# A change to a kernel

A Trainium2 kernel in raw Bass. Each change is traced through the code before it is run; then its result is given, and at the end why.

## The inputs

The reference program's inputs, by name, type and shape:

~~~text
x: float32 [64, 32, 256]
itok_B_1_198: int32 [64]
itok_B_0_7: int32 [64]
itok_B_0_6: int32 [64]
itok_B_0_15: int32 [64]
L0_cond_weights: float32 [200, 32, 32]
L0_attn_Wq: float32 [2048, 256]
L0_attn_Wk: float32 [2048, 256]
L0_attn_Wv: float32 [2048, 256]
L0_attn_Wg: float32 [2048, 256]
L0_attn_Wo: float32 [256, 2048]
L0_attn_Ws1: float32 [16, 256]
L0_attn_Ws2: float32 [1024, 16]
L0_attn_bs2: float32 [1024]
L0_attn_g_norm_weight: float32 [128]
L0_cond2_Wg: float32 [256, 1024]
L0_cond2_Wu: float32 [256, 1024]
L0_cond2_Wd: float32 [1024, 256]
L0_cond2_Ag: float32 [8, 256, 16]
L0_cond2_Bg: float32 [8, 16, 1024]
L0_cond2_Au: float32 [8, 256, 16]
L0_cond2_Bu: float32 [8, 16, 1024]
L0_cond2_Ad: float32 [8, 1024, 16]
L0_cond2_Bd: float32 [8, 16, 256]
L0_ffn_w1: float32 [682, 256]
L0_ffn_w3: float32 [682, 256]
L0_ffn_w2: float32 [256, 682]
L1_cond_W: float32 [256, 256]
L1_cond_A: float32 [8, 16, 256]
L1_cond_Bm: float32 [8, 256, 16]
L1_cond_scalings: float32 [8]
L1_attn_W_qkv: float32 [256, 768]
L1_attn_b_qkv: float32 [768]
L1_attn_W_dense: float32 [256, 256]
L1_attn_b_dense: float32 [256]
L1_cond2_W: float32 [16, 256, 256]
L1_cond2_b: float32 [16, 256]
L1_ffn_w_gate_up: float32 [1408, 256]
L1_ffn_w_down: float32 [256, 704]
~~~

## The kernel

This version passes the check below. Parts that the changes do not touch are left out, as marked.

~~~python
from contextlib import ExitStack
import concourse.bass as bass
from concourse import mybir
from concourse.bass import ds
F32 = mybir.dt.float32
F32R = mybir.dt.float32r
BF16 = mybir.dt.bfloat16
I32 = mybir.dt.int32
ALU = mybir.AluOpType
ACT = mybir.ActivationFunctionType
AX = mybir.AxisListType
P = 128
B, T, D = 64, 32, 256
BPG = P // T
G = B // BPG
KD = D // P
# ... lines 17 to 31 left out
def attention0(nc, k, xres, x, cond, wcond, w_slices, wo, ws1, ws2b, gnorm, rope_cos, rope_sin, maskA, mask01):
    with ExitStack() as ctx:
        sb, psum, sem = k.tools(ctx)
        ident = k.ident
        NW = -(-wcond.shape[0] // P)
        TW = T * T
        PART = KD * 4 * QW // PARTS
# ... lines 39 to 42 left out
        w_hi = sb("w_hi", [P, 2, KD * 4 * QW], F32R)
        w_lo = sb("w_lo", [P, 2, KD * 4 * QW], F32R)
# ... lines 45 to 52 left out
        idx_i = sb("idx_i", [P, B], I32)
        idx_f = sb("idx_f", [P, NW, B])
        hot = sb("hot", [P, NW, B])
# ... lines 56 to 67 left out
        th = sb("th", [P, QW])
# ... lines 69 to 73 left out
        am = sb("am", [P, QW])
# ... lines 75 to 100 left out
        last = wcond.shape[0] - P
# ... lines 102 to 114 left out
        table_in, idx_in, idx_cast, idx_cut, hot_set = [sem(n) for n in "table_in idx_in idx_cast idx_cut hot_set".split()]
# ... lines 116 to 125 left out
        w_in = sem("w_in")
# ... lines 127 to 143 left out
        g_tanh, g_silu = sem("g_tanh"), sem("g_silu")
        y_mm, y_add = sem("y_mm"), sem("y_add")
# ... lines 146 to 180 left out
            def split(n):
                slot, cols = n // G % 2, ds(n % G * SLICE, SLICE)
                pool.wait_ge(w_first, n - G + PARTS + 1)
                pool.tensor_tensor(w_lo[:, slot, cols], w_raw[:, n % RING, :], w_hi[:, slot, cols].bitcast(F32),
                                   ALU.subtract).then_inc(w_second, 1)
# ... lines 186 to 201 left out
            def step(i, nxt, more):
                if nxt:
                    rotate_q(i + 1)
                pool.wait_ge(ok_exp, i + 1)
                pool.tensor_tensor(exz[:, :], ex[:, :], enz[:, :], ALU.mult).then_inc(p_z, 1)
                if nxt:
                    rotate_k(i + 1)
                if more:
                    split(i + LEAD)
                norm(i)
# ... lines 212 to 401 left out
            def split(n):
                slot, cols = n // G % 2, ds(n % G * SLICE, SLICE)
                act.activation(w_hi[:, slot, cols], w_raw[:, n % RING, :], ACT.Copy).then_inc(w_first, 1)
# ... lines 405 to 517 left out
            def y_out(i):
                dve.wait_ge(y_mm, i + 1)
                xr = xres[:, ds(i % G, 1), :].rearrange("p a d -> p (a d)")
                dve.tensor_tensor(xr, OE[:, 0:D], xr, ALU.add).then_inc(y_add, 1)
# ... lines 522 to 587 left out
def mlp0(nc, k, xres, raw, following, idx, wg, wu, wd, ag, au, ad, bg, bu, bd, w1, w3, w2):
    F = wg.shape[2]
    FC = F // P
    W = 512
    RG = W // P
    NS = B * T // W
    BS = W // T
    H = w1.shape[2]
    HC = -(-H // P)
    hw = [min(P, H - m * P) for m in range(HC)]
# ... lines 598 to 600 left out
        sb, psum, sem = k.tools(ctx)
        def split(name, shape):
            return sb(name + "_hi", shape, F32R), sb(name + "_lo", shape, F32R)
# ... lines 604 to 610 left out
        ones = sb("ones", [P, P])
        idx_i, idx_f = sb("idx2_i", [P, B], I32), sb("idx2_f", [P, B])
        hot = sb("hot2", [P, B])
        x_st = sb("x_st2", [P, RG, D])
        xT = split("xT2", [P, KD, W])
# ... lines 616 to 618 left out
        th = sb("th2", [P, 2, W])
# ... lines 620 to 630 left out
        following_in, ad_mm, h_last, f_last, ug_mask = [
            sem("m0_" + n) for n in "following_in ad_mm h_last f_last ug_mask".split()]
        w_in = [sem(f"m0_w_in{n}") for n in range(6)]
# ... lines 634 to 690 left out
            def step(i, nxt=True):
                for m in range(FC - 1):
                    h_low(pool, i * FC + m + 1, m, slice(0, P), h_first, h_second)
                    if isinstance(i, int) and i == 0 and m == 0:
                        low(pool, len(pieces) - 1, w_late)
                if nxt:
                    u_low(i + 1)
                for m in range(HC - 2):
                    h_low(pool, i * HC + m + 1, m, slice(0, hw[m]), f_first, f_second)
# ... lines 700 to 820 left out
            def xT_out(i):
                act.wait_ge(xT_tr, i + 1)
                for c in range(KD):
                    m = act.activation(xT[0][:, c, :], bank[c][:, :], ACT.Copy)
                m.then_inc(xT_first, 1)
# ... lines 826 to 875 left out
            def x_out(i):
                dve.tensor_copy(x_st[:, :, :], xres[:, ds(i * RG, RG), :]).then_inc(x_copy, 1)
# ... lines 878 to 990 left out
def weights1(sb, raw, idx, wc, aa, bm, scal, wqkv, bqkv, wden, bden, cneg, rcos, rsin):
# ... lines 992 to 997 left out
    idx_i = sb("idx3_i", [P, B], I32)[:, :]
    to = [idx_i, take(KD, D), take(KD, P), take(D), take(1), take(KD, 3 * D), take(3 * D), take(KD, D), take(D, rows=1),
          take(T), take(4), take(4)]
    of = [idx.partition_broadcast(P), wc, aa, bm, scal, wqkv, bqkv.partition_broadcast(P), wden, bden.unsqueeze(0),
          cneg, rcos, rsin]
    return to, list(zip(to, of))
def attention1(nc, k, xres, here, last):
    idx_i, wc_s, aa_s, bm_s, scal_s, wqkv_s, bqkv_s, wden_s, bden_s, cneg_s, rcos_s, rsin_s = here
    HD, NH = 16, 16
    with ExitStack() as ctx:
        sb, psum, sem = k.tools(ctx)
        ones = sb("ones3", [1, P])
        idx_f, hot = sb("idx3_f", [P, B]), sb("hot3", [P, B])
        x_st, xT, am_, cT = sb("x_st3", [P, D]), sb("xT3", [P, KD, P]), sb("am3", [P, P]), sb("cT3", [P, KD, P])
        qk = sb("qk3", [P, 2 * NH, 32])
        r1, r2 = sb("r1", [P, 2 * NH, 4]), sb("r2", [P, 2 * NH, 4])
# ... lines 1014 to 1023 left out
        O = psum("O3", [P, 512])
        (following_in, ones_set, idx_cast, hot_set, x_copy, xT_tr, xT_ev, a_mm, a_mask, c_mm, cT_ev, qk_mm, v_mm, qk_add,
         v_add, r_cos, r_sin, r_sum, qT_tr, kT_tr, qT_ev, kT_ev, s_mm, s_cut, s_max, s_sub, s_exp, s_sum, s_rec, e_tr,
         o_mm, o_nrm, oT_tr, oT_ev, y_mm, y_add, pads) = [sem("a1_" + n) for n in (
# ... lines 1028 to 1036 stand in the diff
            return [t[:, ds(r, 1), :].rearrange("p a c -> p (a c)") if len(t.shape) == 3 else t[:, ds(r, 1)] for t in w], n
        block = ctx.enter_context(nc.Block())
        @block.sync
        def _(sp):
            for to, of in last.loads[:2]:
                sp.dma_start(to, of).then_inc(w_in, 16)
# ... lines 1043 to 1048 stand in the diff
            pool.memset(qk[:, :, :], 0.0).then_inc(pads, 1)
            def front(g):
                pool.wait_ge(qk_add, g + 1)
                rot = qk[:, :, 0:4]
                swapped = rot.rearrange("p h (s d) -> p h s d", s=2)[:, :, ::-1, :]
                cos = rcos_s[:, :].unsqueeze(1).to_broadcast([P, 2 * NH, 4])
                sin = rsin_s[:, :].rearrange("p (s d) -> p s d", s=2).unsqueeze(1).to_broadcast([P, 2 * NH, 2, 2])
                pool.tensor_tensor(r1[:, :, :], rot, cos, ALU.mult).then_inc(r_cos, 1)
                pool.tensor_tensor(r2[:, :, :].rearrange("p h (s d) -> p h s d", s=2), swapped, sin, ALU.mult).then_inc(r_sin, 1)
                pool.wait_ge(r_cos, g + 1)
                pool.wait_ge(r_sin, g + 1)
# ... lines 1060 to 1065 stand in the diff
            def turn_x(g):
                pe.wait_ge(x_copy, g + 1)
                pe.wait_ge(v_add, g)
                for c in range(KD):
                    m = pe.transpose(A[:, c * P:(c + 1) * P], x_st[:, c * P:(c + 1) * P], k.ident[:, :])
                m.then_inc(xT_tr, 1)
# ... lines 1072 to 1080 left out
            def condition(g):
                pe.wait_ge(a_mask, g + 1)
                for oc in range(KD):
                    cols = slice(oc * P, (oc + 1) * P)
# ... lines 1085 to 1098 left out
            def turn_qk(g, then=True):
                pe.wait_ge(r_sum, g + 1)
                for n, (bank, done) in enumerate(((QK, qT_tr), (KT, kT_tr))):
                    if n == 1:
                        pe.wait_ge(kT_ev, g)
                    for a in range(4):
# ... lines 1105 to 1108 left out
                        src = qk[:, n * NH + 4 * a:n * NH + 4 * a + 4, :].rearrange("p h d -> p (h d)")
                        m = pe.transpose(bank[:, a * P:(a + 1) * P], src, k.ident[:, :])
                    m.then_inc(done, 1)
            def score(a, r, b):
                rows, cols = slice(32 * r, 32 * r + HD), slice(b * T, (b + 1) * T)
# ... lines 1114 to 1177 left out
        def _(act):
            def x_out(g):
                act.activation(x_st[:, :], xres[:, ds(g, 1), :].rearrange("p a d -> p (a d)"), ACT.Copy).then_inc(x_copy, 1)
            def xT_out(g):
                act.wait_ge(xT_tr, g + 1)
                act.activation(xT[:, :, :].rearrange("p c r -> p (c r)"), A[:, 0:D], ACT.Copy).then_inc(xT_ev, 1)
            def c_out(g):
                act.wait_ge(c_mm, g + 1)
                act.activation(cT[:, :, :].rearrange("p c r -> p (c r)"), A[:, 0:D], ACT.Copy).then_inc(cT_ev, 1)
            def qk_out(g):
                for t_, bank, tr, ev in ((qT, QK, qT_tr, qT_ev), (kT, KT, kT_tr, kT_ev)):
                    act.wait_ge(tr, g + 1)
                    act.wait_ge(s_mm, g)
                    act.activation(t_[:, :, :].rearrange("p c r -> p (c r)"), bank[:, :], ACT.Copy).then_inc(ev, 1)
            def soft(g):
                act.wait_ge(s_sub, g + 1)
                act.activation(ex[:, :, :], sh[:, :, :], ACT.Exp, scale=HD ** -0.5).then_inc(s_exp, 1)
# ... lines 1195 to 1205 stand in the diff
                soft(g)
                if far:
                    xT_out(g + 2)
# ... lines 1209 to 1216 stand in the diff
            c_out(0)
            qk_out(0)
# ... lines 1219 to 1233 stand in the diff
            dve.wait_ge(pads, 1)
            dve.tensor_copy(idx_f[:, :], idx_i[:, :]).then_inc(idx_cast, 1)
            dve.wait_ge(idx_cast, 1)
            dve.tensor_scalar(hot[:, :], idx_f[:, :], k.pcol[:, 0:1], scal_s[:, 0:1], ALU.is_equal, ALU.mult).then_inc(hot_set, 1)
            dve.wait_ge(hot_set, 1)
# ... lines 1239 to 1250 left out
            def cut(g):
# ... lines 1252 to 1264 left out
            def total(g):
                dve.tensor_reduce(sm[:, :], ex[:, :, :], AX.X, ALU.add).then_inc(s_sum, 1)
                dve.wait_ge(s_sum, g + 1)
                dve.reciprocal(rs[:, :].rearrange("p (a b) -> p b a", b=4), sm[:, :].rearrange("p (b a) -> p b a", b=4)).then_inc(s_rec, 1)
            def o_out(g):
                dve.wait_ge(o_mm, g + 1)
                dve.wait_ge(s_rec, g + 1)
                dve.tensor_tensor(heads(o[:, :]), heads(O[:, 0:D]), rs[:, :].unsqueeze(2).to_broadcast([P, NH, HD]),
                                  ALU.mult).then_inc(o_nrm, 1)
            def y_out(g):
                dve.wait_ge(y_mm, g + 1)
# ... lines 1276 to 1282 stand in the diff
                dve.tensor_scalar(sc, am, 1.0 / QMAX, QEPS, ALU.mult, ALU.max).then_inc(wq_scale, 1)
# ... lines 1284 to 1294 stand in the diff
                cut(g)
                soft(g)
# ... lines 1297 to 1317 left out
            step(G - 1, nxt=False, far=False, prep=True)
            o_out(G - 1)
            y_out(G - 1)
# ... lines 1321 to 1626 stand in the diff
    with ExitStack() as whole:
        made = []
        def tools(ctx):
            def sb(name, shape, dt=F32):
                return ctx.enter_context(nc.sbuf_tensor(name, shape, dt))
            def psum(name, shape, dt=F32):
                return ctx.enter_context(nc.psum_tensor(name, shape, dt))
            def sem(name):
                made.append(nc.alloc_semaphore(name=name))
                return made[-1]
# ... lines 1637 to 1643 left out
        sb, _, sem = tools(whole)
        k.ident = sb("ident", [P, P])
        k.pcol = sb("pcol", [P, 1])
        k.prow = sb("prow", [P, 1])
        xres = sb("xres", [P, G, D])
        first = sem("first")
        with nc.Block() as block:
            @block.sync
            def _(sp):
                sp.dma_start(k.ident[:, :], a["identity"]).then_inc(first, 16)
                sp.dma_start(k.pcol[:, :], a["pcol"]).then_inc(first, 16)
                sp.dma_start(k.prow[:, :], a["prow"]).then_inc(first, 16)
                sp.wait_ge(first, 48)
# ... lines 1657 to 1659 left out
        here1, loads1 = weights1(sb, raw, *[a[n] for n in ATT1])
        mlp0(nc, k, xres, raw, loads1, *[a[n] for n in MLP0])
# ... lines 1662 to 1672 stand in the diff
        return a.reshape(a.shape[0] // n, n, a.shape[1]).transpose(1, 0, 2)
    def ranks(a):
        return rows(a.transpose(1, 0, 2).reshape(a.shape[1], P))
# ... lines 1676 to 1685 left out
    return {
# ... lines 1687 to 1697 left out
        "wc": rows(i["L1_cond_W"].T), "aa": rows(i["L1_cond_A"].reshape(P, D).T),
        "bm": i["L1_cond_Bm"].transpose(0, 2, 1).reshape(P, D), "scal": np.repeat(i["L1_cond_scalings"], 16).reshape(P, 1),
# ... lines 1700 to 1706 stand in the diff
    import numpy as np
    def rotary(width):
        inv = 1.0 / np.float32(10000.0) ** (np.arange(0, width, 2, dtype=np.float32) / width)
        angle = np.arange(T, dtype=np.float32)[:, None] * inv[None].astype(np.float32)
        c, s = np.cos(angle), np.sin(angle)
        return np.tile(np.concatenate([c, c], 1), (BPG, 1)), np.tile(np.concatenate([-s, s], 1), (BPG, 1))
    j, t = np.arange(P)[:, None], np.arange(P)[None]
    seen = ((j // T == t // T) & (j <= t)).astype(np.float32)
    cos0, sin0 = rotary(DK)
    cos1, sin1 = rotary(4)
# ... lines 1717 to 1722 stand in the diff
        "cneg": np.tile(later, (BPG, 1)), "rcos1": cos1, "rsin1": sin1,
    }
# ... lines 1725 to 1738 left out
~~~

## The check

Each version is built for the chip and then run in the instruction-level simulator with its race detector on. The run must end, and the outputs must be finite and agree with the reference within bounds. A version can fail by a data race, a semaphore race, a deadlock, NaN or inf, wrong values, a read of memory that it has not written, or a refusal by the build. The simulator fills memory that was never written with NaN and refuses most reads of bytes that still belong to an earlier tile. The race detector takes semaphore waits and drains, with what follows from them, as order. Queue order serves between TensorE's matmuls and transposes, except in the row-tile case below; on another engine it does not order a compute instruction's write after an earlier compute instruction's read, whatever the distance. It also counts as data races, when nothing orders them, two engines on one PSUM bank and 32-partition quadrant, reads included; two matmuls from different row tiles of one tiling mode into one bank and quadrant; and two Pool instructions in which different Q7 cores both read or both write the same 16 partitions, the cores being counted from each operand's start partition. A wait on an engine's compute instruction covers its earlier compute instructions. Most reads of SBUF or PSUM bytes last written under another tensor's name are refused, padding included.

## Change 1, to the kernel above

~~~diff
--- before.py
+++ after.py
@@ -1028,9 +1028,10 @@
             "following_in ones_set idx_cast hot_set x_copy xT_tr xT_ev a_mm a_mask c_mm cT_ev qk_mm v_mm qk_add "
             "v_add r_cos r_sin r_sum qT_tr kT_tr qT_ev kT_ev s_mm s_cut s_max s_sub s_exp s_sum s_rec e_tr "
             "o_mm o_nrm oT_tr oT_ev y_mm y_add pads").split()]
-        w_in, wq_abs, wq_scale, wq_rec, wq_mul, wq_clip, wq_rnd, wq_int = [sem("a1_" + n) for n in (
-            "w_in wq_abs wq_scale wq_rec wq_mul wq_clip wq_rnd wq_int").split()]
-        PREP = G - 2 - last.R1
+        w_in, wq_abs, wq_scale, wq_rec, wq_rnd, wq_int = [sem("a1_" + n) for n in (
+            "w_in wq_abs wq_scale wq_rec wq_rnd wq_int").split()]
+        PREP = G - last.R2 - last.R1
+        e_hot, e_bias, idx4_cast = sem("a1_e_hot"), sem("a1_e_bias"), sem("a1_idx4_cast")
         def chunk(g):
             n = g - PREP
             w, r = (last.w1, n) if not isinstance(g, int) or n < last.R1 else (last.w2, n - last.R1)
@@ -1043,6 +1044,9 @@
             for to, of in last.loads[2:]:
                 sp.dma_start(to, of).then_inc(following_in, 16)
             sp.wait_ge(following_in, 16 * (len(last.loads) - 2))
+            for g in range(last.AHEAD):
+                last.gather(sp, g, following_in)
+            sp.wait_ge(following_in, 16 * (len(last.loads) - 2 + last.AHEAD * BPG))
         @block.gpsimd
         def _(pool):
             pool.memset(ones[:, :], 1.0).then_inc(ones_set, 1)
@@ -1060,6 +1064,17 @@
                 pool.tensor_tensor(rot, r1[:, :, :], r2[:, :, :], ALU.add).then_inc(r_sum, 1)
             with pool.Fori(0, G) as g:
                 front(g)
+            pool.wait_ge(following_in, 16 * (len(last.loads) - 2))
+            pool.tensor_copy(last.idx_f[:, :], last.idx_i[:, :]).then_inc(idx4_cast, 1)
+            pool.wait_ge(idx4_cast, 1)
+            pool.tensor_scalar(last.hot[:, :], last.idx_f[:, :], last.slot[:, 0:1], None, ALU.is_equal).then_inc(e_hot, 1)
+            pool.tensor_copy(last.be_s[:, :], last.be_raw[:, :]).then_inc(e_bias, 1)
+            pool.wait_ge(e_hot, 1)
+            pool.tensor_copy(last.hot_t[:, :, :], last.hot[:, :].unsqueeze(2).to_broadcast([last.BR, B, T])).then_inc(e_hot, 1)
+            low = slice(last.LOW, last.BR)
+            pool.wait_ge(e_hot, 2)
+            pool.wait_ge(e_bias, 1)
+            pool.tensor_tensor(last.be_s[low, :], last.be_raw[low, :], last.be_s[low, :].bitcast(F32), ALU.subtract).then_inc(e_bias, 1)
         @block.tensor
         def _(pe):
             pe.wait_ge(ones_set, 1)
@@ -1195,11 +1210,7 @@
             def oT_out(g):
                 act.wait_ge(oT_tr, g + 1)
                 act.activation(oT[:, :, :].rearrange("p c r -> p (c r)"), O[:, 0:D], ACT.Copy).then_inc(oT_ev, 1)
-            def rounded(g):
-                (w, _, _, _, q), n = chunk(g)
-                act.wait_ge(wq_rnd, n + 1)
-                act.activation(q, w, ACT.Copy, bias=-RND).then_inc(wq_int, 1)
-            def step(g, prev=True, far=True, farther=True, prep=False):
+            def step(g, prev=True, far=True, farther=True):
                 c_out(g + 1)
                 if prev:
                     oT_out(g - 1)
@@ -1209,8 +1220,6 @@
                 qk_out(g + 1)
                 if farther:
                     x_out(g + 3)
-                if prep:
-                    rounded(g)
             x_out(0)
             xT_out(0)
             x_out(1)
@@ -1219,15 +1228,12 @@
             xT_out(1)
             x_out(2)
             step(0, prev=False)
-            with act.Fori(1, PREP) as g:
+            with act.Fori(1, G - 3) as g:
                 step(g)
-            with act.Fori(PREP, G - 3) as g:
-                step(g, prep=True)
-            step(G - 3, farther=False, prep=True)
-            step(G - 2, far=False, farther=False, prep=True)
+            step(G - 3, farther=False)
+            step(G - 2, far=False, farther=False)
             oT_out(G - 2)
             soft(G - 1)
-            rounded(G - 1)
             oT_out(G - 1)
         @block.vector
         def _(dve):
@@ -1276,7 +1282,7 @@
                 xr = xres[:, ds(g, 1), :].rearrange("p a d -> p (a d)")
                 dve.tensor_tensor(xr, O[:, 0:D], xr, ALU.add).then_inc(y_add, 1)
             def rounding(g):
-                (w, am, sc, rc, _), n = chunk(g)
+                (w, am, sc, rc), n = chunk(g)
                 dve.wait_ge(w_in, 32)
                 dve.tensor_reduce(am, w, AX.X, ALU.max, apply_absolute_value=True).then_inc(wq_abs, 1)
                 dve.wait_ge(wq_abs, n + 1)
@@ -1284,11 +1290,10 @@
                 dve.wait_ge(wq_scale, n + 1)
                 dve.reciprocal(rc, sc).then_inc(wq_rec, 1)
                 dve.wait_ge(wq_rec, n + 1)
-                dve.tensor_tensor(w, w, rc.to_broadcast([P, int(w.shape[1])]), ALU.mult).then_inc(wq_mul, 1)
-                dve.wait_ge(wq_mul, n + 1)
-                dve.tensor_scalar(w, w, QMAX, -QMAX, ALU.min, ALU.max).then_inc(wq_clip, 1)
-                dve.wait_ge(wq_clip, n + 1)
-                dve.tensor_scalar(w, w, RND, None, ALU.add).then_inc(wq_rnd, 1)
+                dve.tensor_scalar(w, w, rc, RND, ALU.mult, ALU.add).then_inc(wq_rnd, 1)
+                if not isinstance(g, int) or n < last.R1:
+                    dve.wait_ge(wq_rnd, n + 1)
+                    dve.tensor_scalar(w, w, -RND, sc, ALU.add, ALU.mult).then_inc(wq_int, 1)
             def step(g, prev=True, nxt=True, far=True, prep=False):
                 if prev:
                     o_out(g - 1)
@@ -1321,306 +1326,309 @@
 QMAX, QEPS = 127.0, 1e-8
 RND = 12582912.0
 class Last:
-    def __init__(self, sb, idx, we, be, w1, w2):
-        NE, self.R1, self.R2 = be.shape[0], w1.shape[0] // P, w2.shape[0] // P
-        I1 = w2.shape[1]
-        self.idx_i, self.be_s, self.we_s = sb("idx4_i", [NE, B], I32), sb("be_s", [NE, D]), sb("we_s", [P, NE, KD, D])
-        self.w1 = (sb("w1r", [P, self.R1, D]), sb("am1", [P, self.R1]), sb("sc1", [P, self.R1]), sb("rc1", [P, self.R1]),
-                   sb("w1q", [P, self.R1, D], BF16))
-        self.w2 = (sb("w2r", [P, self.R2, I1]), sb("am2", [P, self.R2]), sb("sc2", [P, self.R2]), sb("rc2", [P, self.R2]),
-                   sb("w2q", [P, self.R2, I1], BF16))
+    AHEAD = 8
+    def __init__(self, sb, idx, we, be, slot, w1, w2):
+        self.we, self.NE = we, we.shape[0]
+        self.BR, self.LOW = be.shape[0], 2 * self.NE
+        self.R1, self.R2, self.I1 = w1.shape[0] // P, w2.shape[0] // P, w2.shape[1]
+        self.idx_i, self.idx_f = sb("idx4_i", [self.BR, B], I32), sb("idx4_f", [self.BR, B])
+        self.slot, self.hot = sb("slot4", [self.BR, 1]), sb("hot4", [self.BR, B])
+        self.hot_t = sb("hot4_t", [self.BR, B, T], F32R)
+        self.be_raw, self.be_s = sb("be_raw", [self.BR, D]), sb("be_s", [self.BR, D], F32R)
+        self.ring = sb("we_ring", [P, self.AHEAD, BPG, KD, D])
+        self.w1 = (sb("w1r", [P, self.R1, D]), sb("am1", [P, self.R1]), sb("sc1", [P, self.R1]), sb("rc1", [P, self.R1]))
+        self.w2 = (sb("w2r", [P, self.R2, self.I1]), sb("am2", [P, self.R2]), sb("sc2", [P, self.R2]), sb("rc2", [P, self.R2]))
         self.loads = [(self.w1[0][:, :, :], w1.rearrange("(c p) d -> p c d", p=P)),
                       (self.w2[0][:, :, :], w2.rearrange("(c p) d -> p c d", p=P)),
-                      (self.idx_i[:, :], idx.partition_broadcast(NE)), (self.be_s[:, :], be), (self.we_s[:, :, :, :], we)]
-def mlp1(nc, k, xres, out, last, be, w1):
-    NE = be.shape[0]
-    I1 = w1.shape[0] // 2
-    R1 = w1.shape[0] // P
-    R2 = last.R2
+                      (self.idx_i[:, :], idx.partition_broadcast(self.BR)), (self.be_raw[:, :], be), (self.slot[:, :], slot)]
+    def gather(self, sp, g, done):
+        for b in range(BPG):
+            e = sp.value_load(self.idx_i[0:1, g * BPG + b:g * BPG + b + 1], min_val=0, max_val=self.NE - 1)
+            sp.dma_start(self.ring[:, g % self.AHEAD, b, :, :],
+                         self.we[ds(e, 1), :, :, :].rearrange("e p c d -> (e p) c d")).then_inc(done, 16)
+def mlp1(nc, k, xres, out, last):
+    I1, R1, R2, AHEAD = last.I1, last.R1, last.R2, last.AHEAD
     HC = -(-I1 // P)
     hw = [min(P, I1 - m * P) for m in range(HC)]
+    W1 = R1 * P
+    NB = -(-W1 // 512)
     with ExitStack() as ctx:
         sb, psum, sem = k.tools(ctx)
-        idx_i, be_s, we_s = last.idx_i, last.be_s, last.we_s
-        (_, _, sc1, _, w1q), (_, _, sc2, _, w2q) = last.w1, last.w2
-        w1qT, w2qT = sb("w1qT", [P, KD, R1 * P], BF16), sb("w2qT", [P, HC, D], BF16)
-        dg = sb("dg", [P, R1 + R2, P])
-        ones = sb("ones4", [P, P])
-        sw1, sw2 = sb("sw1", [P, R1 * P]), sb("sw2", [P, D])
-        idb = sb("idb", [P, P], BF16)
-        idx_f, hot = sb("idx4_f", [NE, B]), sb("hot4", [NE, B])
-        x_st, xTm = sb("x_st4", [P, D]), sb("xTm", [P, BPG, KD, P])
-        hot_st = sb("hot_st", [NE, BPG, T])
-        y_s = sb("y4", [P, 2, D])
-        yq = sb("yq", [P, D], BF16)
-        yqT = sb("yqT", [P, KD, P], BF16)
+        be_s, hot_t, ring = last.be_s, last.hot_t, last.ring
+        (w1r, _, _, _), (w2r, _, sc2, _) = last.w1, last.w2
+        w1_hi, w1_lo = sb("w1_hi", [P, KD, W1], F32R), sb("w1_lo", [P, KD, W1], F32R)
+        w2qT = sb("w2qT", [P, HC, D], BF16)
+        dg, ones, sw2 = sb("dg4", [P, R2, P]), sb("ones4", [P, P]), sb("sw2", [P, D])
+        xT = sb("xT4", [P, 2, KD, P])
+        ys, yqT = sb("y4", [P, 2, D]), sb("yqT", [P, 2, KD, P], F32R)
         row = sb("row4", [P, 4, 8])
-        gu = sb("gu", [P, R1 * P])
-        th, hh, hr = sb("th4", [P, I1]), sb("hh4", [P, I1]), sb("hr4", [P, I1])
-        hq, hqT = sb("hq4", [P, I1], BF16), sb("hqT4", [P, HC, P], BF16)
+        th, hh, hr = sb("th4", [P, I1]), sb("hh4", [P, I1]), sb("hr4", [P, 2, HC * P])
+        hqT = sb("hqT4", [P, 2, HC, P], BF16)
         xo = sb("xo4", [P, 2, D])
-        XT, Y, YT, GU, HT, DN = (psum("XT4", [P, 512]), psum("Y4", [P, 512]), psum("YT4", [P, 1024], BF16),
-                                 psum("GU4", [P, 1536]), psum("HT4", [P, 1024], BF16), psum("DN4", [P, 512]))
-        (wq_tr, dg_set, dg_mm, dg_ev, ones_set, z_set, idx_cast,
-         hot_set, hot_copy, x_copy, xT_tr, xT_ev, y_mm, y_ev, y_abs, y_sc, y_rec, y_clip, y_int, y_tr, yT_ev, gu_mm,
-         gu_ev, sxh, g_tanh, g_t, h_mul, h_abs, sxx, h_sc, h_sc2, h_rec, h_rs, h_rnd, h_clip, h_int, h_tr, hT_ev, d_mm, d_ev, x_add, st) = [
-            sem("m1_" + n) for n in (
-            "wq_tr dg_set dg_mm dg_ev ones_set z_set idx_cast "
-            "hot_set hot_copy x_copy xT_tr xT_ev y_mm y_ev y_abs y_sc y_rec y_clip y_int y_tr yT_ev gu_mm "
-            "gu_ev sxh g_tanh g_t h_mul h_abs sxx h_sc h_sc2 h_rec h_rs h_rnd h_clip h_int h_tr hT_ev d_mm d_ev x_add st").split()]
-        st2 = [st, sem("m1_st_odd")]
-        wq_ev = [sem("m1_wq_ev_even"), sem("m1_wq_ev_odd")]
-        turns = []
-        for c in range(KD):
-            for r0 in range(0, R1, 8):
-                r1 = min(r0 + 8, R1)
-                turns.append(([w1q[:, r, c * P:(c + 1) * P] for r in range(r0, r1)], P, w1qT[:, c, r0 * P:r1 * P]))
-        for r in range(R2):
-            turns.append(([w2q[:, r, m * P:(m + 1) * P] for m in range(HC - 1)], P, w2qT[:, 0:HC - 1, r * P:(r + 1) * P]))
-        turns.append(([w2q[:, r, (HC - 1) * P:I1] for r in range(R2)], hw[-1], w2qT[0:hw[-1], HC - 1, :]))
-        DG = 4
-        diags = [(n, min(n + DG, R1)) for n in range(0, R1, DG)] + [(R1, R1 + R2)]
-        def turned(n):
-            sources, w, to = turns[n]
-            of = [YT, HT][n % 2][0:w, 0:len(sources) * P]
-            return to, of.rearrange("p (m c) -> p m c", c=P) if len(to.shape) == 3 else of
+        XY, Y, GU, HT, DN = (psum("XY4", [P, 512]), psum("Y4", [P, 512]), psum("GU4", [P, NB * 512]), psum("HT4", [P, 1024]),
+                             psum("DN4", [P, 512]))
+        (pads, w_tr, w_hi, w_lo, w2_tr, w2_first, w2_second, dg_set, dg_mm, dg_ev, more_in, xT_tr, xT_ev, y_mm, y_abs, y_sc, y_rec, y_rnd,
+         y_sq, y_tr, yT_ev, gu_mm, g_tanh, h_gate, h_mul, h_abs, h_top, h_rec, h_fac, h_rnd, h_tr, hT_ev, d_mm, d_ev, x_add,
+         st) = [sem("m1_" + n) for n in (
+             "pads w_tr w_hi w_lo w2_tr w2_first w2_second dg_set dg_mm dg_ev more_in xT_tr xT_ev y_mm y_abs y_sc y_rec y_rnd "
+             "y_sq y_tr yT_ev gu_mm g_tanh h_gate h_mul h_abs h_top h_rec h_fac h_rnd h_tr hT_ev d_mm d_ev x_add "
+             "st").split()]
+        TURNED = [[(GU, 0)], [(HT, 0), (DN, 1024)]]
+        BANKS = [(n * 512, min((n + 1) * 512, W1)) for n in range(NB)]
+        def turned(c, a, b):
+            if c == 0:
+                return GU[:, a:b]
+            return HT[:, a:b] if b <= 1024 else DN[:, a - 1024:b - 1024]
+        def parts(a, b):
+            cut = min(max(I1, a), b)
+            return [(x, y, f) for x, y, f in ((a, cut, 0.5), (cut, b, 1.0)) if x < y]
         block = ctx.enter_context(nc.Block())
         @block.sync
         def _(sp):
-            def store(i, e):
-                sp.wait_ge(x_add, i * 2 + e + 1)
-                sp.dma_start(out[ds((i * 2 + e) * P, P), :], xo[:, e, :]).then_inc(st2[e], 16)
-            with sp.Fori(0, G // 2) as i:
-                store(i, 0)
-                store(i, 1)
-            for e in range(2):
-                sp.wait_ge(st2[e], 16 * (G // 2))
+            def store(g):
+                sp.wait_ge(x_add, g + 1)
+                sp.dma_start(out[g * P:(g + 1) * P, :], xres[:, g, :]).then_inc(st, 16)
+            for g in range(G - AHEAD):
+                sp.wait_ge(y_mm, g + 1)
+                last.gather(sp, g + AHEAD, more_in)
+                if g >= 4:
+                    store(g - 4)
+            for g in range(G - AHEAD - 4, G):
+                store(g)
+            sp.wait_ge(st, 16 * G)
         @block.gpsimd
         def _(pool):
-            pool.memset(ones[:, :], 1.0).then_inc(ones_set, 1)
-            pool.memset(xTm[:, :, :, :], 0.0).then_inc(z_set, 1)
-            pool.tensor_copy(idb[:, :], k.ident[:, :]).then_inc(ones_set, 1)
-            pool.wait_ge(hot_set, 1)
-            pool.tensor_copy(hot_st[:, :, :], hot[:, 0:BPG].unsqueeze(2).to_broadcast([NE, BPG, T])).then_inc(hot_copy, 1)
-            for n, (a, b) in enumerate(diags):
-                sc = sc1[:, a:b] if b <= R1 else sc2[:, a - R1:b - R1]
-                pool.tensor_tensor(dg[:, a:b, :], k.ident[:, :].unsqueeze(1).to_broadcast([P, b - a, P]),
-                                   sc.unsqueeze(2).to_broadcast([P, b - a, P]), ALU.mult).then_inc(dg_set, 1)
-            def stationary(g):
-                pool.wait_ge(y_mm, g)
-                pool.tensor_copy(hot_st[:, :, :], hot[:, ds(g * BPG, BPG)].unsqueeze(2).to_broadcast([NE, BPG, T])).then_inc(hot_copy, 1)
-            with pool.Fori(1, G) as g:
-                stationary(g)
+            pool.memset(hr[:, :, :], RND).then_inc(pads, 1)
+            pool.memset(w2qT[:, :, :], 0.0).then_inc(pads, 1)
+            pool.memset(ones[:, :], 1.0 / QMAX).then_inc(pads, 1)
+            for r in range(R2):
+                pool.tensor_scalar(dg[:, r, :], k.ident[:, :], sc2[:, r:r + 1], None, ALU.mult).then_inc(dg_set, 1)
+            def square(g):
+                pool.wait_ge(y_sc, g + 1)
+                s = row[:, g % 4, 1:2]
+                pool.tensor_tensor(row[:, g % 4, 3:4], s, s, ALU.mult).then_inc(y_sq, 1)
+            def add(g):
+                pool.wait_ge(d_ev, g + 1)
+                pool.tensor_tensor(xres[:, g, :], xres[:, g, :], xo[:, g % 2, :], ALU.add).then_inc(x_add, 1)
+            square(0)
+            square(1)
+            for g in range(G):
+                if g + 2 < G:
+                    square(g + 2)
+                if g >= 1:
+                    add(g - 1)
+            add(G - 1)
         @block.tensor
         def _(pe):
             def turn_x(g):
-                pe.wait_ge(x_copy, g + 1)
+                if g >= 1:
+                    pe.wait_ge(xT_ev, g)
+                if g >= 3:
+                    pe.wait_ge(yT_ev, g - 1)
                 for c in range(KD):
-                    m = pe.transpose(XT[:, c * P:(c + 1) * P], x_st[:, c * P:(c + 1) * P], k.ident[:, :])
+                    m = pe.transpose(XY[:, c * P:(c + 1) * P], xres[:, g, c * P:(c + 1) * P], k.ident[:, :])
                 m.then_inc(xT_tr, 1)
             def experts(g):
                 pe.wait_ge(xT_ev, g + 1)
-                pe.wait_ge(hot_copy, g + 1)
-                pe.wait_ge(y_ev, g)
-                pe.matmul(Y[:, 0:D], hot_st[:, :, :].rearrange("e b t -> e (b t)"), be_s[:, :], start=True, stop=False)
-                for b in range(BPG):
-                    e = pe.value_load(idx_i[0:1, ds(g * BPG + b, 1)], min_val=0, max_val=NE - 1)
+                if g >= AHEAD:
+                    pe.wait_ge(more_in, 16 * BPG * (g - AHEAD + 1))
+                if g >= 1:
+                    pe.wait_ge(y_rnd, g)
+                hot = hot_t[:, g * BPG:(g + 1) * BPG, :].rearrange("e b t -> e (b t)")
+                pe.matmul(Y[:, 0:D], hot, be_s[:, :], start=True, stop=False)
+                for c in range(KD):
+                    for b in range(BPG):
+                        rows = slice(b * T, (b + 1) * T)
+                        m = pe.matmul(Y[rows, 0:D], xT[:, g % 2, c, rows], ring[:, g % AHEAD, b, c, :], start=False,
+                                      stop=(c == KD - 1), tile_position=(0, b * T))
+                m.then_inc(y_mm, 1)
+            def turn_y(g):
+                pe.wait_ge(y_rnd, g + 1)
+                pe.wait_ge(xT_ev, min(max(3, g + 2), G))
+                if g >= 1:
+                    pe.wait_ge(yT_ev, g)
+                for c in range(KD):
+                    m = pe.transpose(XY[:, D + c * P:D + (c + 1) * P], ys[:, g % 2, c * P:(c + 1) * P], k.ident[:, :])
+                m.then_inc(y_tr, 1)
+            def gate_up(g):
+                pe.wait_ge(yT_ev, g + 1)
+                for n, (a, b) in enumerate(BANKS):
+                    if g >= 1 and n < 2:
+                        pe.wait_ge((h_gate, h_mul)[n], g)
                     for c in range(KD):
-                        m = pe.matmul(Y[:, 0:D], xTm[:, b, c, :], we_s[:, ds(e, 1), c, :], start=False,
-                                      stop=(b == BPG - 1 and c == KD - 1))
-                m.then_inc(y_mm, 1)
-            def gate_up(g):
-                pe.wait_ge(y_int, g + 1)
-                for c in range(KD):
-                    m = pe.transpose(YT[:, c * P:(c + 1) * P], yq[:, c * P:(c + 1) * P], idb[:, :])
-                m.then_inc(y_tr, 1)
-                pe.wait_ge(yT_ev, g + 1)
-                pe.wait_ge(gu_ev, g)
-                for n in range(0, R1 * P, 512):
-                    cols = slice(n, min(n + 512, R1 * P))
-                    for c in range(KD):
-                        m = pe.matmul(GU[:, cols], yqT[:, c, :], w1qT[:, c, cols], start=(c == 0), stop=(c == KD - 1))
-                m.then_inc(gu_mm, 1)
+                        pe.matmul(GU[:, a:b], yqT[:, g % 2, c, :], w1_hi[:, c, a:b], start=(c == 0), stop=False)
+                        m = pe.matmul(GU[:, a:b], yqT[:, g % 2, c, :], w1_lo[:, c, a:b], start=False, stop=(c == KD - 1))
+                    m.then_inc(gu_mm, 1)
             def turn_h(g):
-                pe.wait_ge(h_int, g + 1)
+                pe.wait_ge(h_rnd, g + 1)
+                if g >= 1:
+                    pe.wait_ge(hT_ev, g)
                 for m in range(HC):
-                    q = pe.transpose(HT[0:hw[m], m * P:(m + 1) * P], hq[:, m * P:m * P + hw[m]], idb[:, :])
+                    q = pe.transpose(HT[:, m * P:(m + 1) * P], hr[:, g % 2, m * P:(m + 1) * P], k.ident[:, :])
                 q.then_inc(h_tr, 1)
             def down(g):
                 pe.wait_ge(hT_ev, g + 1)
-                pe.wait_ge(d_ev, g)
+                if g >= 1:
+                    pe.wait_ge(d_ev, g)
                 for m in range(HC):
-                    q = pe.matmul(DN[:, 0:D], hqT[0:hw[m], m, :], w2qT[0:hw[m], m, :], start=(m == 0), stop=(m == HC - 1))
+                    q = pe.matmul(DN[:, 0:D], hqT[:, g % 2, m, :], w2qT[:, m, :], start=(m == 0), stop=(m == HC - 1))
                 q.then_inc(d_mm, 1)
-            def step(g, front=True, back=True, x=True):
-                if front:
+            def turn_w1(c):
+                for a, b in BANKS:
+                    for r in range(a // P, b // P):
+                        m = pe.transpose(turned(c, r * P, (r + 1) * P), w1r[:, r, c * P:(c + 1) * P], k.ident[:, :])
+                    m.then_inc(w_tr, 1)
+            def turn_w2(r):
+                pe.wait_ge(w_lo, (NB, 2 * NB)[r])
+                for m in range(HC):
+                    q = pe.transpose([GU, HT][r][0:hw[m], m * P:(m + 1) * P], w2r[:, r, m * P:m * P + hw[m]], k.ident[:, :])
+                q.then_inc(w2_tr, 1)
+            turn_x(0)
+            turn_w1(0)
+            turn_x(1)
+            turn_w1(1)
+            experts(0)
+            turn_x(2)
+            turn_w2(0)
+            turn_w2(1)
+            pe.wait_ge(pads, 3)
+            pe.wait_ge(dg_set, R2)
+            pe.matmul(DN[:, 0:D], ones[:, :], dg[:, :, :].rearrange("p n c -> p (n c)"), start=True, stop=True).then_inc(dg_mm, 1)
+            experts(1)
+            turn_y(0)
+            pe.wait_ge(w2_first, 1)
+            for g in range(G):
+                gate_up(g)
+                if g >= 1:
+                    turn_h(g - 1)
+                else:
+                    pe.wait_ge(w2_second, 1)
+                    pe.wait_ge(dg_ev, 1)
+                if g + 1 < G:
+                    turn_y(g + 1)
+                if g + 2 < G:
                     experts(g + 2)
-                if back:
-                    turn_h(g)
-                if x:
+                if g + 3 < G:
                     turn_x(g + 3)
-                if back:
-                    down(g)
-                if front:
-                    gate_up(g + 2)
-            turn_x(0)
-            experts(0)
-            turn_x(1)
-            pe.wait_ge(ones_set, 2)
-            for n, (sources, w, _) in enumerate(turns):
-                if n >= 2:
-                    pe.wait_ge(wq_ev[n % 2], n // 2)
-                for j, src in enumerate(sources):
-                    m = pe.transpose([YT, HT][n % 2][0:w, j * P:(j + 1) * P], src, idb[:, :])
-                m.then_inc(wq_tr, 1)
-                if 1 <= n <= len(diags):
-                    a, b = diags[n - 1]
-                    pe.wait_ge(dg_set, n)
-                    to = GU[:, a * P:b * P] if b <= R1 else DN[:, 0:D]
-                    pe.matmul(to, ones[:, :], dg[:, a:b, :].rearrange("p n c -> p (n c)"),
-                              start=True, stop=True).then_inc(dg_mm, 1)
-            pe.wait_ge(dg_ev, 1)
-            pe.wait_ge(wq_ev[0], (len(turns) + 1) // 2)
-            pe.wait_ge(wq_ev[1], len(turns) // 2)
-            gate_up(0)
-            step(-1, back=False)
-            step(0)
-            with pe.Fori(1, G - 3) as g:
-                step(g)
-            step(G - 3, x=False)
-            step(G - 2, front=False, x=False)
-            step(G - 1, front=False, x=False)
+                if g >= 1:
+                    down(g - 1)
+            turn_h(G - 1)
+            down(G - 1)
         @block.scalar
         def _(act):
-            def x_out(g):
-                act.activation(x_st[:, :], xres[:, ds(g, 1), :].rearrange("p a d -> p (a d)"), ACT.Copy).then_inc(x_copy, 1)
             def xT_out(g):
                 act.wait_ge(xT_tr, g + 1)
-                act.wait_ge(y_mm, g)
-                for b in range(BPG):
-                    cols = slice(b * T, (b + 1) * T)
-                    m = act.activation(xTm[:, b, :, cols], XT[:, 0:D].rearrange("p (c r) -> p c r", c=KD)[:, :, cols], ACT.Copy)
-                m.then_inc(xT_ev, 1)
-            def y_out(g):
-                act.wait_ge(y_clip, g + 1)
-                act.activation(yq[:, :], y_s[:, g % 2, :], ACT.Copy, bias=-RND).then_inc(y_int, 1)
+                if g >= 2:
+                    act.wait_ge(y_mm, g - 1)
+                act.activation(xT[:, g % 2, :, :].rearrange("p c r -> p (c r)"), XY[:, 0:D], ACT.Copy).then_inc(xT_ev, 1)
+            def yT_out(g):
                 act.wait_ge(y_tr, g + 1)
-                act.activation(yqT[:, :, :].rearrange("p c r -> p (c r)"), YT[:, 0:D], ACT.Copy).then_inc(yT_ev, 1)
+                act.activation(yqT[:, g % 2, :, :].rearrange("p c r -> p (c r)"), XY[:, D:2 * D], ACT.Copy,
+                               bias=-RND).then_inc(yT_ev, 1)
             def gate(g):
-                act.wait_ge(gu_ev, g + 1)
-                act.wait_ge(sxh, g + 1)
-                act.activation(th[:, :], gu[:, 0:I1], ACT.Tanh, scale=row[:, g % 4, 3:4]).then_inc(g_tanh, 1)
-            def h_out(g):
-                act.wait_ge(h_clip, g + 1)
-                act.activation(hq[:, :], hr[:, :], ACT.Copy, bias=-RND).then_inc(h_int, 1)
+                for n in range(2):
+                    a, b = n * 512, min((n + 1) * 512, I1)
+                    act.wait_ge(gu_mm, NB * g + n + 1)
+                    act.activation(th[:, a:b], GU[:, a:b], ACT.Tanh, scale=row[:, g % 4, 1:2]).then_inc(g_tanh, 1)
+            def hT_out(g):
                 act.wait_ge(h_tr, g + 1)
-                act.activation(hqT[:, 0:HC - 1, :].rearrange("p c r -> p (c r)"), HT[:, 0:(HC - 1) * P], ACT.Copy)
-                act.activation(hqT[0:hw[-1], HC - 1, :], HT[0:hw[-1], (HC - 1) * P:HC * P], ACT.Copy).then_inc(hT_ev, 1)
-            def step(g, front=True, mid=True, back=True, x=True, far=True):
-                if back:
-                    h_out(g)
-                if x:
+                act.activation(hqT[:, g % 2, :, :].rearrange("p c r -> p (c r)"), HT[:, 0:HC * P], ACT.Copy,
+                               bias=-RND).then_inc(hT_ev, 1)
+            def w1_high(c):
+                for n, (a, b) in enumerate(BANKS):
+                    act.wait_ge(w_tr, c * NB + n + 1)
+                    for x, y, f in parts(a, b):
+                        m = act.activation(w1_hi[:, c, x:y], turned(c, x, y), ACT.Copy, scale=f)
+                    m.then_inc(w_hi, 1)
+            xT_out(0)
+            w1_high(0)
+            xT_out(1)
+            w1_high(1)
+            xT_out(2)
+            act.wait_ge(w2_tr, 1)
+            act.wait_ge(pads, 2)
+            act.activation(w2qT[:, 0:HC - 1, 0:P], GU[:, 0:(HC - 1) * P].rearrange("p (m c) -> p m c", c=P), ACT.Copy, bias=-RND)
+            act.activation(w2qT[0:hw[-1], HC - 1, 0:P], GU[0:hw[-1], (HC - 1) * P:HC * P], ACT.Copy, bias=-RND).then_inc(w2_first, 1)
+            yT_out(0)
+            for g in range(G):
+                gate(g)
+                if g >= 1:
+                    hT_out(g - 1)
+                if g + 1 < G:
+                    yT_out(g + 1)
+                if g + 3 < G:
                     xT_out(g + 3)
-                if far:
-                    x_out(g + 4)
-                if front:
-                    y_out(g + 2)
-                if mid:
-                    gate(g + 1)
-            x_out(0)
-            act.wait_ge(z_set, 1)
-            xT_out(0)
-            x_out(1)
-            for n in range(0, len(turns), 2):
-                act.wait_ge(wq_tr, n + 1)
-                act.activation(*turned(n), ACT.Copy).then_inc(wq_ev[0], 1)
-            xT_out(1)
-            x_out(2)
-            y_out(0)
-            step(-1, back=False)
-            with act.Fori(0, G - 4) as g:
-                step(g)
-            step(G - 4, far=False)
-            step(G - 3, x=False, far=False)
-            step(G - 2, front=False, x=False, far=False)
-            step(G - 1, front=False, mid=False, x=False, far=False)
+            hT_out(G - 1)
         @block.vector
         def _(dve):
-            dve.tensor_copy(idx_f[:, :], idx_i[:, :]).then_inc(idx_cast, 1)
-            dve.wait_ge(idx_cast, 1)
-            dve.tensor_scalar(hot[:, :], idx_f[:, :], k.prow[0:NE, 0:1], None, ALU.is_equal).then_inc(hot_set, 1)
+            def w1_low(c):
+                for n, (a, b) in enumerate(BANKS):
+                    dve.wait_ge(w_hi, c * NB + n + 1)
+                    for x, y, f in parts(a, b):
+                        m = dve.scalar_tensor_tensor(out=w1_lo[:, c, x:y], in0=turned(c, x, y), scalar=f,
+                                                     in1=w1_hi[:, c, x:y].bitcast(F32), op0=ALU.mult, op1=ALU.subtract)
+                    m.then_inc(w_lo, 1)
             def front(g):
                 r = row[:, g % 4, :]
-                ys = y_s[:, g % 2, :]
                 dve.wait_ge(y_mm, g + 1)
                 dve.tensor_reduce(r[:, 0:1], Y[:, 0:D], AX.X, ALU.max, apply_absolute_value=True).then_inc(y_abs, 1)
                 dve.wait_ge(y_abs, g + 1)
                 dve.tensor_scalar(r[:, 1:2], r[:, 0:1], 1.0 / QMAX, QEPS, ALU.mult, ALU.max).then_inc(y_sc, 1)
                 dve.wait_ge(y_sc, g + 1)
                 dve.reciprocal(r[:, 2:3], r[:, 1:2]).then_inc(y_rec, 1)
-                dve.tensor_scalar(r[:, 3:4], r[:, 1:2], 0.5, None, ALU.mult).then_inc(sxh, 1)
                 dve.wait_ge(y_rec, g + 1)
-                dve.tensor_scalar(ys, Y[:, 0:D], r[:, 2:3], QMAX, ALU.mult, ALU.min).then_inc(y_ev, 1)
-                dve.wait_ge(y_ev, g + 1)
-                dve.tensor_scalar(ys, ys, -QMAX, RND, ALU.max, ALU.add).then_inc(y_clip, 1)
-                dve.wait_ge(sxh, g + 1)
-                dve.tensor_tensor(r[:, 4:5], r[:, 3:4], r[:, 1:2], ALU.mult).then_inc(sxx, 1)
-            def mid(g):
-                dve.wait_ge(gu_mm, g + 1)
-                dve.tensor_tensor(gu[:, :], GU[:, 0:R1 * P], sw1[:, :], ALU.mult).then_inc(gu_ev, 1)
-            def hid(g):
-                r = row[:, g % 4, :]
-                dve.wait_ge(g_tanh, g + 1)
-                dve.scalar_tensor_tensor(out=hh[:, :], in0=th[:, :], scalar=1.0, in1=gu[:, 0:I1], op0=ALU.add, op1=ALU.mult).then_inc(g_t, 1)
-                dve.wait_ge(g_t, g + 1)
-                dve.tensor_tensor(hr[:, :], hh[:, :], gu[:, I1:2 * I1], ALU.mult).then_inc(h_mul, 1)
+                if g >= 2:
+                    dve.wait_ge(y_tr, g - 1)
+                dve.tensor_scalar(ys[:, g % 2, :], Y[:, 0:D], r[:, 2:3], RND, ALU.mult, ALU.add).then_inc(y_rnd, 1)
+            def hidden(g):
+                dve.wait_ge(g_tanh, 2 * g + 2)
+                dve.scalar_tensor_tensor(out=hh[:, :], in0=th[:, :], scalar=1.0, in1=GU[:, 0:I1], op0=ALU.add,
+                                         op1=ALU.mult).then_inc(h_gate, 1)
+                dve.wait_ge(h_gate, g + 1)
+                dve.wait_ge(gu_mm, NB * g + NB)
+                if g >= 2:
+                    dve.wait_ge(h_tr, g - 1)
+                dve.tensor_tensor(hr[:, g % 2, 0:I1], hh[:, :], GU[:, I1:2 * I1], ALU.mult).then_inc(h_mul, 1)
+            def quantise(g):
+                r, h = row[:, g % 4, :], hr[:, g % 2, 0:I1]
                 dve.wait_ge(h_mul, g + 1)
-                dve.tensor_reduce(r[:, 5:6], hr[:, :], AX.X, ALU.max, apply_absolute_value=True).then_inc(h_abs, 1)
+                dve.tensor_reduce(r[:, 4:5], h, AX.X, ALU.max, apply_absolute_value=True).then_inc(h_abs, 1)
                 dve.wait_ge(h_abs, g + 1)
-                dve.wait_ge(sxx, g + 1)
-                dve.tensor_tensor(r[:, 6:7], r[:, 5:6], r[:, 4:5], ALU.mult).then_inc(h_sc, 1)
-                dve.wait_ge(h_sc, g + 1)
-                dve.tensor_scalar(r[:, 6:7], r[:, 6:7], 1.0 / QMAX, QEPS, ALU.mult, ALU.max).then_inc(h_sc2, 1)
-                dve.wait_ge(h_sc2, g + 1)
-                dve.reciprocal(r[:, 7:8], r[:, 6:7]).then_inc(h_rec, 1)
+                dve.wait_ge(y_sq, g + 1)
+                dve.tensor_scalar(r[:, 5:6], r[:, 4:5], r[:, 3:4], QMAX * QEPS, ALU.mult, ALU.max).then_inc(h_top, 1)
+                dve.wait_ge(h_top, g + 1)
+                dve.reciprocal(r[:, 6:7], r[:, 5:6]).then_inc(h_rec, 1)
                 dve.wait_ge(h_rec, g + 1)
-                dve.tensor_tensor(r[:, 7:8], r[:, 7:8], r[:, 4:5], ALU.mult).then_inc(h_rs, 1)
-                dve.wait_ge(h_rs, g + 1)
-                dve.tensor_scalar(hr[:, :], hr[:, :], r[:, 7:8], QMAX, ALU.mult, ALU.min).then_inc(h_rnd, 1)
-                dve.wait_ge(h_rnd, g + 1)
-                dve.tensor_scalar(hr[:, :], hr[:, :], -QMAX, RND, ALU.max, ALU.add).then_inc(h_clip, 1)
-            def back(g, e, i):
+                dve.tensor_scalar(r[:, 7:8], r[:, 6:7], r[:, 3:4], QMAX, ALU.mult, ALU.mult).then_inc(h_fac, 1)
+                dve.wait_ge(h_fac, g + 1)
+                dve.tensor_scalar(h, h, r[:, 7:8], RND, ALU.mult, ALU.add).then_inc(h_rnd, 1)
+            def back(g):
                 dve.wait_ge(d_mm, g + 1)
-                dve.wait_ge(st2[e], 16 * i)
-                dve.scalar_tensor_tensor(out=xo[:, e, :], in0=DN[:, 0:D], scalar=row[:, g % 4, 6:7], in1=sw2[:, :],
+                if g >= 2:
+                    dve.wait_ge(x_add, g - 1)
+                dve.scalar_tensor_tensor(out=xo[:, g % 2, :], in0=DN[:, 0:D], scalar=row[:, g % 4, 5:6], in1=sw2[:, :],
                                          op0=ALU.mult, op1=ALU.mult).then_inc(d_ev, 1)
-                dve.wait_ge(d_ev, g + 1)
-                xr = xres[:, ds(g, 1), :].rearrange("p a d -> p (a d)")
-                dve.tensor_tensor(xo[:, e, :], xo[:, e, :], xr, ALU.add).then_inc(x_add, 1)
-            def step(g, e=0, i=0, ahead=True, mid_=True, behind=True):
-                if ahead:
+            dve.wait_ge(pads, 1)
+            w1_low(0)
+            w1_low(1)
+            front(0)
+            dve.wait_ge(w2_tr, 2)
+            dve.wait_ge(pads, 2)
+            dve.tensor_scalar(w2qT[:, 0:HC - 1, P:D], HT[:, 0:(HC - 1) * P].rearrange("p (m c) -> p m c", c=P), -RND, None, ALU.add)
+            dve.tensor_scalar(w2qT[0:hw[-1], HC - 1, P:D], HT[0:hw[-1], (HC - 1) * P:HC * P], -RND, None, ALU.add).then_inc(w2_second, 1)
+            dve.wait_ge(dg_mm, 1)
+            dve.tensor_copy(sw2[:, :], DN[:, 0:D]).then_inc(dg_ev, 1)
+            front(1)
+            for g in range(G):
+                if g >= 1:
+                    quantise(g - 1)
+                hidden(g)
+                if g + 2 < G:
                     front(g + 2)
-                if mid_:
-                    mid(g + 1)
-                if behind:
-                    back(g, e, i)
-                if mid_:
-                    hid(g + 1)
-            front(0)
-            for n in range(1, len(turns), 2):
-                dve.wait_ge(wq_tr, n + 1)
-                dve.tensor_copy(*turned(n)).then_inc(wq_ev[1], 1)
-            dve.wait_ge(dg_mm, len(diags))
-            dve.tensor_copy(sw1[:, :], GU[:, 0:R1 * P])
-            dve.tensor_copy(sw2[:, :], DN[:, 0:D]).then_inc(dg_ev, 1)
-            step(-1, behind=False)
-            step(0, 0, 0)
-            step(1, 1, 0)
-            with dve.Fori(1, G // 2 - 1) as i:
-                step(i * 2, 0, i)
-                step(i * 2 + 1, 1, i)
-            step(G - 2, 0, G // 2 - 1, ahead=False)
-            step(G - 1, 1, G // 2 - 1, ahead=False, mid_=False)
+                if g >= 1:
+                    back(g - 1)
+            quantise(G - 1)
+            back(G - 1)
 class Kit:
     pass
 def build(nc, a, out):
@@ -1662,11 +1670,11 @@
         last = Last(sb, *[a[n] for n in MLP1])
         attention1(nc, k, xres, here1, last)
         renew()
-        mlp1(nc, k, xres, out, last, a["be"], a["w1i"])
+        mlp1(nc, k, xres, out, last)
 ATT0 = "x cond wcond w_slices wo ws1 ws2b gnorm rope_cos rope_sin mask_scale mask01".split()
 MLP0 = "ada0 wg wu wd ag au ad bg bu bd w1 w3 w2".split()
 ATT1 = "ada1 wc aa bm scal wqkv1 bqkv1 wden bden cneg rcos1 rsin1".split()
-MLP1 = "expert we be w1i w2i".split()
+MLP1 = "expert we be slot w1i w2i".split()
 def layout(i):
     import numpy as np
     def rows(a, n=P):
@@ -1700,7 +1708,7 @@
         "wqkv1": rows(i["L1_attn_W_qkv"][:, by_part]), "bqkv1": i["L1_attn_b_qkv"][by_part],
         "wden": rows(i["L1_attn_W_dense"]), "bden": i["L1_attn_b_dense"],
         "expert": i["itok_B_0_15"],
-        "we": i["L1_cond2_W"].reshape(-1, KD, P, D).transpose(2, 0, 1, 3), "be": i["L1_cond2_b"],
+        "we": i["L1_cond2_W"].reshape(-1, KD, P, D).transpose(0, 2, 1, 3), "be": np.concatenate([i["L1_cond2_b"]] * 3),
         "w1i": i["L1_ffn_w_gate_up"], "w2i": i["L1_ffn_w_down"],
     }
 def constants():
@@ -1717,6 +1725,7 @@
     later = np.where(np.arange(T)[None] > np.arange(T)[:, None], np.float32(-1e30), np.float32(0))
     return {
         "identity": np.eye(P, dtype=np.float32),
+        "slot": np.where(np.arange(3 * 16) // 16 == 1, -1, np.arange(3 * 16) % 16).astype(np.float32).reshape(3 * 16, 1),
         "pcol": (np.arange(P) // 16).astype(np.float32).reshape(P, 1), "prow": np.arange(P, dtype=np.float32).reshape(P, 1),
         "rope_cos": np.tile(cos0, (1, HQ)), "rope_sin": np.tile(sin0, (1, HQ)),
         "mask_scale": np.tile(seen * np.float32(DK ** -0.5), (1, HQ)), "mask01": np.tile(seen, (1, HQ)),
~~~

### Trace

1. The hunks, in order.
- attention1 semaphores: wq_mul and wq_clip go; e_hot, e_bias and idx4_cast come. PREP becomes G - R2 - R1.
- attention1 SP: `gather` for groups 0 to 7 into `ring`, on following_in.
- attention1 Pool: idx_f, hot, hot_t, be_s.
- attention1 ACT: `rounded` and its loop split go.
- attention1 DVE: rounding fused, w1 dequantised in place.
- Last: `ring` [P,8,4,KD,D] replaces we_s; slot, hot_t and be_raw are new.
- mlp1 rewritten: banks XY, Y, GU, HT, DN, the semaphore `more_in`, unrolled loops.
- build, layout, constants: `we` as expert, partition, chunk, column; `be` three times; `slot`.

2. Rounding. G = 16 and R2 = D/128 = 2, so PREP equals the old G - 2 - R1. Each chunk waits wq_abs before w is overwritten, and `dve.wait_ge(wq_rnd, n + 1)` before the second in-place op. Without the clip, |w|·rc is at most about 127, and adding RND rounds it to 127. w1 becomes q·sc and w2 stays q + RND; mlp1 subtracts RND from w2 only. Values agree. ACT's removed block leaves no wait on wq_int.

3. Bias and one-hot. Are two differently placed Pool cores unordered on be_s? The copy covers partitions 0..47, the subtract 32..47, and cores are counted from the start partition, so different cores touch 32..47. `pool.wait_ge(e_bias, 1)` orders them. Rows 16..31 have slot -1, hence a zero one-hot; rows 0..15 give the high part and 32..47 the low part. be_s and hot_t are complete before mlp1's block, provided the block boundary orders them, as it must for xres too.

4. following_in. Three loads give 48, and SP passes `sp.wait_ge(following_in, 16 * (len(last.loads) - 2))` before any gather. Pool's wait for 48 therefore cannot be met by a gather in place of a load. The 32 gathers are awaited as a total, 16·35 = 560. This closes.

5. Start of mlp1. turn_w1(0) fills GU; turn_w1(1) fills HT and DN. DVE reads a bank only after ACT's w_hi for it. turn_w2(0) waits w_lo NB before reusing GU, turn_w2(1) waits 2·NB before HT, and the DN matmul follows it. Gate_up(0) follows `pe.wait_ge(w2_first, 1)`. The first turn_h follows w2_second. PSUM: 1 + 1 + NB + 2 + 1 banks; the old GU of 1536 columns bounds NB at 3, giving 8.

6. Does the start deadlock? PE's experts(0) needs xT_ev 1, ACT's first act. experts(1) needs y_rnd 1 from front(0), which precedes DVE's wait on w2_tr. dg_mm is issued before experts(1), so front(1) is reached. Trip 0 experts(2) needs y_rnd 2, from front(1). Closes.

7. XY is shared by both halves. turn_y(0) waits xT_ev 3, after turn_x(0..2). In trip g, turn_y(g+1) waits min(g+3, 16), all x turns issued so far. turn_x(g+3) waits yT_ev g+2, all y turns issued so far. For g = 5: 8 and 7, which match. At g = 14, turn_y(15) waits 16. No bank conflict here.

8. Y accumulation. The start=True matmul writes 128 partitions and sets bits over all four quadrants; the tiled matmuls add into partitions 32b..32b+31 with all 128 rows each, so only the column tile changes. Reuse of Y waits y_rnd g, which ends DVE's reads.

9. GU reuse: bank 0 waits h_gate g, itself after both tanh pieces; bank 1 waits h_mul g, and bank 2 follows. th is rewritten only after gu_mm of the next trip, which implies h_gate. hr waits h_tr g-1, ys waits y_tr g-1, xo waits x_add g-1. Row slot 5 is rewritten by quantise(g) after back(g-1) waited x_add g-2, which implies back(g-4) ended. hr's padding is RND from the memset, so it transposes to zero after the bias, against zeroed w2qT. These close.

10. Scales. Gate columns carry 0.5, tanh uses sx, and (th+1)·0.5·gate is silu over sx. The maximum times sx², at least 127·QEPS, is inverted and multiplied by sx²·127; sw2 carries 1/127. The result is consistent.

11. Ring refills in mlp1. Slot reuse: SP waits `sp.wait_ge(y_mm, g + 1)` before `last.gather(sp, g + AHEAD, more_in)`. Group 8 goes to slot 0 after experts(0); the slot is free. This side closes.

12. Ring refills, the reading side. experts(8) runs after `pe.wait_ge(more_in, 16 * BPG * (g - AHEAD + 1))`, that is 64. Each group is four DMAs of 16. Can anything but group 8 supply those 64? SP issues group 8 at y_mm ≥ 1, group 9 at y_mm ≥ 2, group 10 at y_mm ≥ 3, with no wait on more_in between. PE reaches experts(8) only after experts(7), so up to eight groups may already be issued, all raising one semaphore.
If one engine's share of group 8 is late, 60 increments from group 8 and 4 from group 9 make 64, and PE reads slot 0 with rows missing.

13. Does the shared queue close that? The Trainium skill's DMA page states that completion is not FIFO per issuing engine, that nothing orders DMAs over the 16 engines, and that two in-flight DMAs on one semaphore let a wait for 16·(k+1) pass before DMA k has landed; it asks for one semaphore per slot. SP's y_mm waits show only that earlier reads ended. The store waits on x_add do not mention more_in. The first store wait is x_add 1, at SP's trip 4, after groups 8..12 are out. Nothing closes the question. Only the last wait, 512 at experts(15), is a full total; the waits 64..448 are prefixes.

14. The removed code held to the opposite rule: stores used `st2[e]`, one semaphore per parity, with DVE waiting `st2[e]` before refilling that buffer. The new `st` is safe only because it is awaited as a total, 256. more_in has no such form.

15. Remaining: SP's gather reads idx_i[0:1] at g·4+b up to 63, in range; the source view is [P, KD, D] like the ring slot. Stores cover 0..3 and then 4..15. SBUF grows by the ring (64 KiB against 32 KiB) plus about 8 KiB of hot_t; the total cannot be formed from the printed lines.

16. Weighing. The banks, slots and scales close by named waits. The one fault found is the prefix wait on more_in, first met at experts(8), where increments of groups 8 and 9 can both meet the value 64. It shows as a semaphore race; the same gap read as unordered DMA writes to `ring` would be a data race, ranked second. The expected outcome is a failure by the semaphore race.

Verdict before the run: it fails with a semaphore race (chance of passing: 23 in 100).

### Result

The version failed with a semaphore race.

~~~text
SemaphoreRace: PE (I-6398) waits for semaphore $110 m1_more_in >= 64, which can be met by SP (I-5459) (incremented it to 16), SP (I-5473) (incremented it to 32), SP (I-5487) (incremented it to 48), SP (I-5501) (incremented it to 64) and also by SP (I-5864) (incremented it to 464), SP (I-5878) (incremented it to 480), SP (I-5892) (incremented it to 496), SP (I-5906) (incremented it to 512): on hardware the wait may pass after either.
~~~

## Trying a fix

Step 12 found this fault: PE's wait for 64 on m1_more_in, in experts(8), can be met by SP's four group-8 increments, or by later gathers, here group 15's 464 to 512. A repair must give each ring slot its own count, keeping the gathers running ahead.

~~~diff
--- before.py
+++ after.py
@@ -1368,10 +1368,11 @@
         XY, Y, GU, HT, DN = (psum("XY4", [P, 512]), psum("Y4", [P, 512]), psum("GU4", [P, NB * 512]), psum("HT4", [P, 1024]),
                              psum("DN4", [P, 512]))
-        (pads, w_tr, w_hi, w_lo, w2_tr, w2_first, w2_second, dg_set, dg_mm, dg_ev, more_in, xT_tr, xT_ev, y_mm, y_abs, y_sc, y_rec, y_rnd,
+        (pads, w_tr, w_hi, w_lo, w2_tr, w2_first, w2_second, dg_set, dg_mm, dg_ev, xT_tr, xT_ev, y_mm, y_abs, y_sc, y_rec, y_rnd,
          y_sq, y_tr, yT_ev, gu_mm, g_tanh, h_gate, h_mul, h_abs, h_top, h_rec, h_fac, h_rnd, h_tr, hT_ev, d_mm, d_ev, x_add,
          st) = [sem("m1_" + n) for n in (
-             "pads w_tr w_hi w_lo w2_tr w2_first w2_second dg_set dg_mm dg_ev more_in xT_tr xT_ev y_mm y_abs y_sc y_rec y_rnd "
+             "pads w_tr w_hi w_lo w2_tr w2_first w2_second dg_set dg_mm dg_ev xT_tr xT_ev y_mm y_abs y_sc y_rec y_rnd "
              "y_sq y_tr yT_ev gu_mm g_tanh h_gate h_mul h_abs h_top h_rec h_fac h_rnd h_tr hT_ev d_mm d_ev x_add "
              "st").split()]
+        more_in = [sem(f"m1_more_in{n}") for n in range(AHEAD)]
         TURNED = [[(GU, 0)], [(HT, 0), (DN, 1024)]]
         BANKS = [(n * 512, min((n + 1) * 512, W1)) for n in range(NB)]
@@ -1391,5 +1392,5 @@
             for g in range(G - AHEAD):
                 sp.wait_ge(y_mm, g + 1)
-                last.gather(sp, g + AHEAD, more_in)
+                last.gather(sp, g + AHEAD, more_in[g % AHEAD])
                 if g >= 4:
                     store(g - 4)
@@ -1432,5 +1433,5 @@
                 pe.wait_ge(xT_ev, g + 1)
                 if g >= AHEAD:
-                    pe.wait_ge(more_in, 16 * BPG * (g - AHEAD + 1))
+                    pe.wait_ge(more_in[g % AHEAD], 16 * BPG * (g // AHEAD))
                 if g >= 1:
                     pe.wait_ge(y_rnd, g)
~~~

With G = 16 and AHEAD = 8, each slot is refilled once in mlp1, so 64 on its semaphore is the full total of its four DMAs and no other group can contribute. Seven more semaphores are allocated; the failing one had number 110, so room under 256 is likely. A value error or another race hidden by this message remains possible, but the other waits traced close. Chance of passing: 83 in 100.

The patched version passed the check.

The pass confirms that a semaphore per ring slot closes the reported race, and that no other race or deadlock, wrong value or build refusal that the check looks for was behind it. The patched version was not run on a chip. The patch cures the fault: 64 is now the full total of a slot's refill in `mlp1`. It adds no wait and keeps the gathers ahead, for seven more semaphores. The "must" before the patch is too strict: by the rule below, SP could instead wait on the one semaphore for the earlier groups' full count before it issues the next group's gathers (not run).

## Why change 1 failed

A wait for at least a count of DMA increments not yet waited for is safe from another increment only if that increment is ordered after the wait or after the counted ones. Here the increments of groups 9 to 15 are ordered neither after experts(8)'s wait nor after those of group 8: the Trainium skill's DMA page states that completion is not FIFO per issuing engine. Before the change `we_s` was loaded once, under a full-total wait, with no refills. On a chip, experts(8) could multiply by rows in `ring` not yet refilled (not run).

The trace in hindsight. The forecast was right. Step 12 decided it, and step 13 closed the queue-order escape. Step 12's example pairs groups 8 and 9; the checker named a later group, which step 12's "up to eight groups" allows. Step 14's "more_in has no such form" is too broad: the wait at experts(15) is 512, the full total, as step 12's wait formula gives and step 13 says. Step 15's "SBUF grows by the ring (64 KiB against 32 KiB) plus about 8 KiB of hot_t" leaves out `w1_hi` and `w1_lo`, together 16·W1 bytes per partition, and on the other side the removed `w1qT`, `w1q`, `sw1`, `gu` and the w1 part of `dg`, 4·W1 bytes each. Step 3 rested on an assumed block boundary. The patched version's pass settles for the checker the doubts on space, banks and slot reuse. The data race ranked second is the same gap, absent there.

To carry over. When a change prefetches into a ring by DMA, check whether each later refill's increments on the same semaphore are ordered after the wait, or after the increments that the wait counts; if they are ordered after neither, the wait can pass before its own slot has landed.
